# A change to a kernel

A Trainium2 kernel in raw Bass. Each change is traced through the code before it is run; then its result is given, and at the end why.

## The inputs

From the reference program:

~~~python
kernel_name = 'mk_xattn_ffn_d1_seqx_r4_c5d6ed'
~~~

The reference program's inputs, by name, type and shape:

~~~text
x: float32 [4, 512, 256]
ctx_1024: float32 [4, 512, 256]
L0_xattn_wq: float32 [256, 256]
L0_xattn_bq: float32 [256]
L0_xattn_wk: float32 [256, 256]
L0_xattn_bk: float32 [256]
L0_xattn_wv: float32 [256, 256]
L0_xattn_bv: float32 [256]
L0_xattn_wo: float32 [256, 256]
L0_xattn_bo: float32 [256]
L0_ffn_positions: int32 [256]
L0_ffn_theta: float32 [32]
L0_ffn_gamma1: float32 [256]
L0_ffn_gamma2: float32 [256]
L0_ffn_q_w: float32 [256, 1024]
L0_ffn_q_b: float32 [1024]
L0_ffn_k_w: float32 [256, 1024]
L0_ffn_k_b: float32 [1024]
L0_ffn_v_w: float32 [256, 1024]
L0_ffn_v_b: float32 [1024]
L0_ffn_o_w: float32 [1024, 256]
L0_ffn_o_b: float32 [256]
L0_ffn_router_w: float32 [256, 31]
L0_ffn_router_b: float32 [31]
L0_ffn_sh_w1: float32 [256, 256]
L0_ffn_sh_b1: float32 [256]
L0_ffn_sh_w2: float32 [256, 256]
L0_ffn_sh_b2: float32 [256]
L0_ffn_re_w1: float32 [31, 256, 256]
L0_ffn_re_b1: float32 [31, 256]
L0_ffn_re_w2: float32 [31, 256, 256]
L0_ffn_re_b2: float32 [31, 256]
~~~

## The kernel

This version passes the check below. Parts that the changes do not touch are left out, as marked.

~~~python
from contextlib import ExitStack
import numpy as np
import concourse.bass as bass
from concourse import mybir
from concourse.alu_op_type import AluOpType as ALU
F32 = mybir.dt.float32
F32R = mybir.dt.float32r
BF16 = mybir.dt.bfloat16
I32 = mybir.dt.int32
U32 = mybir.dt.uint32
ACT = mybir.ActivationFunctionType
AX = mybir.AxisListType
P = 128
B, S, D = 4, 512, 256
# ... lines 15 to 18 left out
H = 16
D1 = D // H
D2 = 64
W2 = H * D2
QUADS = B * H // 4
# ... lines 24 to 26 left out
NT = (TOK * TOPK + E * (P - 1)) // P
# ... lines 28 to 30 left out
TWO_PI = 2 * np.pi
# ... lines 32 to 49 left out
    def sb(self, name, shape, dt=F32):
        return self.stack.enter_context(self.nc.sbuf_tensor(f"{self.tag}_{name}", shape, dt))
    def ps(self, name, cols=512):
        return self.stack.enter_context(self.nc.psum_tensor(f"{self.tag}_{name}", [P, cols], F32))
    def sem(self, name):
        self.sems.append(self.nc.alloc_semaphore(f"{self.tag}_{name}"))
        return self.sems[-1]
# ... lines 57 to 79 left out
def project1(nc, c, t):
    a = Alloc(nc, "p1")
    with a.stack:
# ... lines 83 to 90 left out
        high, low = c.rot[:, :, 0, :].bitcast(F32R), c.rot[:, :, 1, :].bitcast(F32R)
# ... lines 92 to 100 left out
        qk_mul, qk_full, split, v_mul, v_full = (a.sem(n) for n in ("qk_mul", "qk_full", "split", "v_mul", "v_full"))
# ... lines 102 to 118 left out
        def _(sp):
# ... lines 120 to 128 left out
            for u in range(4 * B):
                b, is_q, m = u // 4, u % 4 >= 2, u % 2
                sp.wait_ge(split, u + 1)
                dst = (t["qs1"] if is_q else t["ks1"])[b * H + 8 * m:b * H + 8 * m + 8]
                parts = [(high, 0), (low, D1), (high, 2 * D1)] if is_q else [(high, 0), (high, D1), (low, 2 * D1)]
                for src, row in parts:
                    sp.dma_start(dst[:, row:row + D1, :], src[:, u % 4, :].bitcast(F32)).then_inc(stack_out[u % 4], 16)
# ... lines 136 to 144 left out
        def _(act):
# ... lines 146 to 149 left out
            act.dma_start(bv[:, :], t["L0_xattn_bv"].to_broadcast([P, D])).then_inc(w_in, 16)
            act.wait_ge(w_in, 16 * 6)
            act.activation(bq4[:, :], bq[:, :], ACT.Copy, scale=SCALE).then_inc(bq_scaled, 1)
# ... lines 153 to 157 left out
            def unit(u):
                is_q, m = u % 4 >= 2, u % 2
                act.wait_ge(qk_mul, u + 1)
                if u >= 4:
                    act.wait_ge(split, u - 3)
                if u == 2:
                    act.wait_ge(bq_scaled, 1)
                act.activation(full[:, u % 4, :], qb[u % 2][:, :], ACT.Identity,
                               bias=(bq4 if is_q else bk)[:, m:m + 1], scale=SCALE if is_q else 1.0).then_inc(qk_full, 1)
# ... lines 167 to 183 left out
            for table, scaled in ((c.sin, c.sin_q), (c.cos, c.cos_q)):
                act.activation(scaled[:, :], table[:, :], ACT.Copy, scale=D2 ** -0.5)
        @block.tensor
        def _(pe):
            def turn(src, banks, b, copied, turned):
                for k in range(DC):
# ... lines 190 to 192 left out
                    for s in range(SB):
                        mm = pe.transpose(banks[n % 2][:, P * s:P * s + P], src[:, SB * b + s, P * k:P * k + P],
                                          c.ident[:, :])
                    mm.then_inc(turned, 1)
            def unit(u, w, src):
# ... lines 198 to 200 left out
                for k in range(DC):
                    mm = pe.matmul(qb[u % 2][:, :], w[:, k, P * m:P * m + P], src[:, k, S * b:S * b + S],
# ... lines 203 to 232 left out
        def _(dve):
            def angles():
# ... lines 235 to 241 left out
                for i, quarter in enumerate((0.0, 0.25)):
                    tr = turn[:, i, :]
                    steps = [lambda: dve.tensor_scalar(whole[:, :], angle[:, :], 1.0 / TWO_PI, quarter, ALU.mult, ALU.add),
# ... lines 245 to 253 left out
                    for s in steps:
# ... lines 255 to 273 left out
            def parts(u):
# ... lines 275 to 279 left out
                dve.tensor_sub(low[:, u % 4, :], full[:, u % 4, :], high[:, u % 4, :].bitcast(F32)).then_inc(split, 1)
# ... lines 281 to 295 left out
                    dve.wait_ge(x_turned, n + 1)
                    dve.tensor_copy(xT[:, k, S * b:S * b + S], tb[2 + n % 2][:, :]).then_inc(x_copied, 1)
                if b + 1 < B:
                    norm(b + 1)
                parts(4 * b + 2)
                parts(4 * b + 3)
def attention(nc, c, t, two):
    a = Alloc(nc, "a2" if two else "a1")
    stacks_q, stacks_k, values_d, out_d, sums_d = (
        t["qs2" if two else "qs1"], t["ks2" if two else "ks1"], t["vs2" if two else "vs1"], t["o2" if two else "o1"],
        t["s2"])
# ... lines 307 to 313 stand in the diff
    KS = D2 if two else SP1
    SLOTS = 8
    OUTS = 2 if two else 1
    with a.stack:
        qa = a.sb("qa", [P, SLOTS, S], F32R) if two else None
# ... lines 319 to 325 stand in the diff
        junk = a.sb("junk", [P, 10 * P], BF16)
        mx = a.sb("mx", [P, 2, SB])
        mxr = a.sb("mxr", [P, 2, SB], F32R)
        ones = a.sb("ones", [P, 32]) if two else None
        part = a.sb("part", [P, 8, S - P]) if two else None
        osb = a.sb("osb", [P, 2, S])
        ssb = a.sb("ssb", [P, S]) if two else None
        sc = [a.ps("sc0"), a.ps("sc1")]
        sc.append(sc[0] if two else a.ps("sc2"))
        mrow = a.ps("mrow")
        st = a.ps("st", 1536)
        ob = a.ps("ob")
        sums = a.ps("sums") if two else None
        loaded = [a.sem(f"loaded{i}") for i in range(8)]
# ... lines 340 to 346 stand in the diff
        first_in, inverted = a.sem("first_in"), a.sem("inverted")
        rec = a.sb("rec", [P, EARLY * S * H // P]) if two else None
        block = a.stack.enter_context(nc.Block())
        def ge(eng, sem, it, per_pass, const):
            if not isinstance(it, int):
                assert PEELED * per_pass + const > 0
                eng.wait_ge(sem, per_pass * it + const)
            elif per_pass * it + const > 0:
                eng.wait_ge(sem, per_pass * it + const)
        def steps(eng, step, last, end=PASSES):
            for s in range(8 * PEELED):
                step(s // 8, s % 8)
            with eng.Fori(PEELED, end) as it:
                for r in range(8):
                    step(it, r)
            for s in range(8 * end, last + 1):
                step(s // 8, s % 8)
        def there(it, r):
            return not isinstance(it, int) or 0 <= 8 * it + r < HEADS
        @block.sync
        def _(sp):
            def load_stacks(it, j):
# ... lines 369 to 377 stand in the diff
                        sp.dma_start(km[0:SP1, r, :].bitcast(F32), stacks_k[8 * it + r]).then_inc(loaded[r], 16)
                        sp.dma_start(qm[KR:KR + 1, r, :].bitcast(F32), zero[:, :]).then_inc(loaded[r], 16)
            def load_values(it, j):
                ge(sp, pv_done, it, 8, 4 * j - 4)
                src = values_d[2 * it + j].rearrange("(kb p) d -> p kb d", p=P)
                if two:
                    sp.dma_start(vals[:, j % 2, :, :, :].rearrange("p kb h d -> p kb (h d)"), src).then_inc(v_loaded[j % 2], 16)
                else:
                    for kb in range(SB):
                        sp.dma_start(vals[:, j % 2, kb, :, 0:D1], src[:, kb, :].rearrange("p (h d) -> p h d", h=4))\
                          .then_inc(v_loaded[j % 2], 16)
# ... lines 389 to 400 left out
            def next_stage():
                if two:
                    for sl in range(2):
                        sp.wait_ge(s_stored[sl], 16 * EARLY * SB // 2)
# ... lines 405 to 408 left out
                for sl in range(2):
                    sp.wait_ge(stored[sl], 16 * SB // 2)
                for m in range(DC):
                    heads = out_d[2 * m:2 * m + 2].rearrange("q h d n -> (q h) d n")
                    sp.dma_start(c.rT[:, 0, m, :], heads[:, D1:D1 + 1, :].to_broadcast([8, D1, S])).then_inc(first_in, 16)
                    sp.dma_start(c.oT[:, 0, m, :], heads[:, 0:D1, :]).then_inc(first_in, 16)
                sp.dma_start(c.wo[:, :, :], t["L0_xattn_wo"].rearrange("(k p) n -> p k n", p=P)).then_inc(c.small_in, 16)
                sp.dma_start(c.bo[:, :], t["L0_xattn_bo"].to_broadcast([P, D])).then_inc(c.small_in, 16)
                sp.dma_start(c.g1[:, :], t["L0_ffn_gamma1"].to_broadcast([P, D])).then_inc(c.small_in, 16)
                sp.dma_start(c.bqk[:, 0, :], t["L0_ffn_q_b"]).then_inc(c.small_in, 16)
                sp.dma_start(c.bqk[:, 1, :], t["L0_ffn_k_b"]).then_inc(c.small_in, 16)
                sp.dma_start(c.bv[:, :], t["L0_ffn_v_b"]).then_inc(c.small_in, 16)
                sp.dma_start(c.x[:, 0, :, :], t["x"][0].rearrange("(s p) d -> p s d", p=P)).then_inc(c.small_in, 16)
            def inputs_stored(batches):
                if two:
                    for i in range(4):
                        sp.wait_ge(c.u_out[i], 64 * 2 * batches)
                    for i in range(2):
                        sp.wait_ge(c.v2_out[i], 16 * 2 * batches)
                    return
                for i in range(4):
                    sp.wait_ge(c.stack_out[i], 16 * 3 * batches)
                for n in range(2 * batches):
                    if n >= 2 * batches - 4:
                        sp.wait_ge(c.v1_out[n % 4], 32 * (n // 4 + 1))
            if not two:
                sp.wait_ge(c.rows1, 4)
            inputs_stored(PEELED * 8 // H)
            for n in range(2 * PEELED):
                load_stacks(n // 2, n % 2)
                if n == 0:
                    sp.wait_ge(set_up, 4)
                if n >= 3:
                    store_quad(0, n - 3)
                if n:
                    load_values((n - 1) // 2, (n - 1) % 2)
            if two:
                load_experts(0, E - 4 * (PASSES - PEELED))
            inputs_stored(B)
            if two:
                sp.dma_start(c.w1[:, :, DC * FF:], t["L0_ffn_re_b1"]).then_inc(c.w1_in, 16)
            with sp.Fori(PEELED, PASSES) as it:
                for j in range(2):
# ... lines 452 to 454 left out
                    if two:
                        load_experts(4 * it + (E - 4 * PASSES) + 2 * j, 2)
            load_values(PASSES - 1, 1)
            next_stage()
            for n in range(2 * PASSES - 3, 2 * PASSES):
                if two and n == 2 * PASSES - 1:
                    sp.wait_ge(inverted, 1)
                    sp.dma_start(t["r2"][0:EARLY * SB].rearrange("q h n -> (q h n)").rearrange("(p n) -> p n", p=P), rec[:, :])\
                      .then_inc(c.r2_out, 16)
                store_quad(n // 2, n % 2)
            for sl in range(2):
                sp.wait_ge(stored[sl], 16 * PASSES * OUTS)
                if two:
                    sp.wait_ge(s_stored[sl], 16 * PASSES)
        @block.gpsimd
        def _(pool):
# ... lines 471 to 480 stand in the diff
            def select(cols):
                pool.nop(nofuse=True)
                return pool.affine_select(out=cols, in_=cols, compare_op=ALU.is_ge, fill=0.0, base=0,
                                          pattern=[[0, cols.shape[1]], [1, P]], channel_multiplier=-1)
            def step(it, r):
                if there(it, r - 2):
                    h = r - 2
                    for n, (lo, hi) in enumerate(((0, P), (S, S + P), (KCOL[3], KCOL[2] + P))):
                        ge(pool, exp_done, it, 24, 3 * h + n + 1)
                        select(probs[:, h % 8, lo:hi].rearrange("p (b n) -> p b n", n=P)).then_inc(masked, 1)
                    if two:
                        ge(pool, masked, it, 24, 3 * h + 3)
                        acc = part[:, h % 8, :]
                        pool.tensor_tensor(acc, probs[:, h % 8, P:S], probs[:, h % 8, KCOL[1]:KCOL[1] + KLEN[1]], ALU.add)\
                            .then_inc(summed, 1)
                        for n, kb in enumerate((2, 3)):
                            ge(pool, summed, it, 24, 3 * h + n + 1)
                            rest = part[:, h % 8, P * (kb - 1):S - P]
                            pool.tensor_tensor(rest, rest, probs[:, h % 8, KCOL[kb]:KCOL[kb] + KLEN[kb]], ALU.add)\
                                .then_inc(summed, 1)
            steps(pool, step, HEADS + 1)
# ... lines 502 to 506 left out
        def _(pe):
            def score(out, sl, qb, n):
                q, k = slice(P * qb, P * qb + P), slice(0, n)
                if two:
                    pe.matmul(out, qa[:, sl, q], ka[:, sl, k], start=True, stop=False)
                return pe.matmul(out, qm[:, sl, q], km[:, sl, k], start=not two, stop=True)
            def shifted(sl, kb, half):
                out = st[:, KCOL[kb]:KCOL[kb] + KLEN[kb]]
                k, q = slice(P * kb, P * kb + P), slice(P * kb, S)
                if two and half == 0:
                    pe.matmul(out, ka[:, sl, k], qa[:, sl, q], start=True, stop=False)
                if half == 1:
                    return pe.matmul(out, km[:, sl, k], qm[:, sl, q], start=not two, stop=True)
            def values(n, j, it, kb):
                for hh in range(2 if two else 4):
                    hq = 2 * (j // 2) + hh if two else hh
                    M = D2 if two else 32
                    mm = pe.matmul(ob[M * hh:M * hh + M, P * kb:S], vals[:, n % 2, kb, hq, :],
                                   probs[:, (4 * n + hq) % 8, KCOL[kb]:KCOL[kb] + KLEN[kb]],
                                   start=(kb == 0), stop=(kb == (2 if two else 3)), tile_position=(0, M * hh))
                return mm
            def step(it, r):
                new, old, mid, late = there(it, r), there(it, r - 2), there(it, r - 1), there(it, r - 6)
                h, sl, osl = r - 2, r % SLOTS, (r - 2) % SLOTS
# ... lines 531 to 538 stand in the diff
                    score(sc[0][:, :], sl, 3, S).then_inc(scored, 1)
                    if not two:
                        ge(pe, reduced, it, 24, 3 * r - 1)
                        score(sc[2][:, 0:2 * P], sl, 1, 2 * P).then_inc(scored, 1)
                if old:
                    ge(pe, row_set, it, 8, r - 1)
                    ge(pe, exp_done, it, 24, 3 * (h - 1) + 1)
                    shifted(osl, 0, 0)
                    shifted(osl, 0, 1).then_inc(st_done, 1)
                    ge(pe, exp_done, it, 24, 3 * (h - 1) + 2)
                    shifted(osl, 1, 0)
                    shifted(osl, 1, 1)
                    shifted(osl, 3, 0)
                if late:
# ... lines 553 to 555 left out
                    if two:
                        ge(pe, masked, it, 24, 3 * (4 * n + 2 * (j // 2) + 2))
# ... lines 558 to 560 left out
                    else:
                        ge(pe, masked, it, 24, 3 * (4 * n + 4) - (0 if j else 2))
# ... lines 563 to 571 left out
                if late:
                    if two:
                        mm = values(n, j, it, kbs[1])
                        if j == 3:
                            ge(pe, summed, it, 24, 3 * (4 * n + 4))
                            ge(pe, s_copied, it, 2, n)
                            for hq in range(4):
                                pe.matmul(sums[32 * hq:32 * hq + 32, 0:P], ones[:, :], probs[:, (4 * n + hq) % 8, 0:P],
                                          start=True, stop=True, tile_position=(0, 32 * hq))
                            for hq in range(4):
                                mm = pe.matmul(sums[32 * hq:32 * hq + 32, P:S], ones[:, :], part[:, (4 * n + hq) % 8, :],
# ... lines 583 to 591 left out
                if new:
                    if two:
                        ge(pe, reduced, it, 24, 3 * r + 1)
                        score(sc[2][:, 0:2 * P], sl, 1, 2 * P).then_inc(scored, 1)
                    ge(pe, reduced, it, 24, 3 * r)
                    score(sc[1][:, 0:3 * P], sl, 2, 3 * P)
                    score(sc[1][:, 3 * P:S], sl, 0, P).then_inc(scored, 1)
                if old:
                    ge(pe, exp_done, it, 24, 3 * h)
                    shifted(osl, 2, 0)
                    shifted(osl, 2, 1).then_inc(st_done, 1)
            pe.wait_ge(set_up, 4)
            if two:
                pe.wait_ge(rows_set, 3)
            else:
                pe.wait_ge(c.rows1, 4)
# ... lines 608 to 626 stand in the diff
                if there(it, r - 2):
                    exps(1)
                if there(it, r - 1):
                    h = r - 1
                    ge(act, turned, it, 8, h + 1)
                    act.activation(qm[KR:KR + 1, h % SLOTS, :], mrow[0:1, :], ACT.Copy).then_inc(row_set, 1)
                if there(it, r - 2):
                    exps(2)
                if not two and isinstance(it, int) and it == 1 and r < 3:
                    n = ("L0_ffn_q_w", "L0_ffn_k_w", "L0_ffn_v_w")[r]
                    act.dma_start(c.wqkv[:, r, :, :], t[n].rearrange("(k p) n -> p k n", p=P)).then_inc(c.wqkv_in, 16)
                p = r - 6
                if p % (4 // OUTS) == 4 // OUTS - 1 and there(it, p):
                    n = p // (4 // OUTS)
                    ge(act, pv_done, it, 8, p + 1)
                    ge(act, stored[n % 2], it, 16 * OUTS, 16 * (n // 2))
                    act.activation(osb[:, n % 2, :], ob[:, :], ACT.Copy).then_inc(o_copied, 1)
                    if two and n % 2 == 1:
                        n = n // 2
# ... lines 646 to 654 stand in the diff
                n = P * qb + P
                dve.nop(nofuse=True)
# ... lines 657 to 672 stand in the diff
                    ge(dve, scored, it, 24, 3 * r + 3)
                    largest(it, r, sc[1][:, 0:3 * P], 2)
                    largest(it, r, sc[1][:, 3 * P:S], 0).then_inc(reduced, 1)
                    ge(dve, reduced, it, 24, 3 * r + 3)
                    ge(dve, turned, it, 8, r - 1)
                    dve.tensor_copy(mxr[:, r % 2, :], mx[:, r % 2, :]).then_inc(maxed, 1)
            if two:
# ... lines 680 to 687 stand in the diff
            else:
                for m in range(DC):
                    dve.reciprocal(c.rT[:, 0, m, :], c.rT[:, 0, m, :]).then_inc(inverted, 1)
class Tally:
    def __init__(self, sem):
        self.sem, self.n = sem, 0
    def add(self, instruction, by=1):
        self.n += by
        instruction.then_inc(self.sem, by)
        return self.n
def inverse_root(dve, r, cols, tick, rooted, n):
# ... lines 699 to 710 left out
def project2(nc, c, t):
    a = Alloc(nc, "p2")
    with a.stack:
        oT, rT, x, wo, bo, g1, bqk, bv = c.oT, c.rT, c.x, c.wo, c.bo, c.g1, c.bqk, c.bv
        srec = a.sb("srec", [(B - 1) * H, S])
# ... lines 716 to 726 left out
        bvp, ones = a.sb("bvp", [33, W2], F32R), a.sb("ones", [33, P], F32R)
        prod = c.wqkv[:, 0:2, :, :].rearrange("p i k (m n) -> p i (k m) n", n=S)
        ROT = 4
        rot, roth = c.rot, c.roth
        vout = c.vout[:, :].rearrange("p (n d) -> p n d", n=2)
        op = [a.ps("op0"), a.ps("op1")]
        vb = [a.ps("vb0"), a.ps("vb1")]
        ub = [a.ps(f"ub{i}") for i in range(4)]
        s_in, r_out, small_in = a.sem("s_in"), a.sem("r_out"), c.small_in
        o_in = [a.sem(f"o_in{i}") for i in range(B)]
        x_in = [a.sem(f"x_in{i}") for i in range(B)]
        srec_done, xb_done = a.sem("srec_done"), a.sem("xb_done")
        projected, x1_done, xn_done, root_asked, rooted, squared = (a.sem(n) for n in (
            "projected", "x1_done", "xn_done", "root_asked", "rooted", "squared"))
        t_done, h_copied, parts_done, split_h, split_l = (a.sem(n) for n in (
            "t_done", "h_copied", "parts_done", "split_h", "split_l"))
# ... lines 743 to 748 stand in the diff
        block = a.stack.enter_context(nc.Block())
        UNITS = 8
        def flat(x):
            return x.rearrange("p i d -> p (i d)")
        @block.sync
        def _(sp):
            sp.dma_start(srec[:, :], t["o1"][SB:, :, D1, :].rearrange("q h n -> (q h) n")).then_inc(s_in, 16)
            def load(b):
                if b >= 2:
                    sp.wait_ge(projected, SB * (b - 1))
                    sp.wait_ge(x1_done, SB * (b - 1))
                sp.dma_start(x[:, b % 2, :, :], t["x"][b].rearrange("(s p) d -> p s d", p=P)).then_inc(x_in[b], 16)
                for m in range(DC):
                    q = SB * b + 2 * m
                    sp.dma_start(oT[:, b % 2, m, :], t["o1"][q:q + 2, :, 0:D1, :].rearrange("q h d n -> (q h) d n")).then_inc(o_in[b], 16)
                    if b == 1 and m == 0:
                        sp.wait_ge(srec_done, 1)
                        sp.dma_start(t["r1"][SB:].rearrange("q h n -> (q h) n"), srec[:, :]).then_inc(r_out, 16)
                        sp.wait_ge(r_out, 16)
                    heads = t["r1"][q:q + 2].rearrange("q h (o n) -> (q h) o n", o=1)
                    sp.dma_start(rT[:, b % 2, m, :], heads.to_broadcast([8, D1, S])).then_inc(o_in[b], 16)
            def store(b):
                sp.wait_ge(xn_done, SB * (b + 1))
                for src, name in ((x1, "x1"), (xn, "xn")):
                    sp.dma_start(t[name][SB * b:SB * b + SB].rearrange("s p d -> p s d"), src[:, b % 2, :, :])\
                      .then_inc(r_st[b % 2], 16)
# ... lines 775 to 785 stand in the diff
                if b + 2 < B:
                    load(b + 2)
                for u in range(UNITS * b, UNITS * b + UNITS):
                    if u:
                        store_unit(u - 1)
                    if u % 2 == 0:
                        continue
                    i = u // 2
                    sp.wait_ge(v_full, 2 * (i + 1))
                    sp.dma_start(t["vs2"][SB * b:SB * b + SB, P * (i % SB):P * (i % SB) + P, :].rearrange("g p d -> p g d"),
                                 vout[:, i % 2, :].rearrange("p (g d) -> p g d", g=4)).then_inc(v_out[i % 2], 16)
# ... lines 797 to 802 stand in the diff
        def _(act):
            def high_weight(i):
                act.activation(wh[i][:, :, :], c.wqkv[:, i, :, :], ACT.Copy).then_inc(split_h, 1)
            def aside(b, n):
                cols = slice(SB * b, SB * b + SB)
                if n == 3:
                    act.wait_ge(root_asked, 2 * b + 1)
                    act.activation(r1[:, 1, cols], r1[:, 0, cols], ACT.Sqrt).then_inc(rooted, 1)
                if n == 4:
                    act.wait_ge(shifted, b + 1)
                    if b >= 2:
                        act.wait_ge(r_st[b % 2], 32 * (b // 2))
                    for i in range(SB):
                        m = SB * b + i
                        act.activation(xn[:, b % 2, i, :], x1[:, b % 2, i, :], ACT.Identity, bias=shift[:, m:m + 1],
                                       scale=r1[:, 3, m:m + 1]).then_inc(xf_done, 1)
# ... lines 819 to 837 left out
            def rotated_high(u):
                if u >= ROT:
                    act.wait_ge(u_out[u % ROT], 64 * (u // ROT))
                for half in range(2):
                    act.wait_ge(rotated, 2 * u + half + 1)
                    act.activation(roth[:, u % ROT, half, :], rot[:, u % ROT, half, :], ACT.Copy).then_inc(rot_high, 1)
# ... lines 844 to 860 left out
        def _(pe):
# ... lines 862 to 886 left out
                    cols = slice(2 * P * g + P * half, 2 * P * g + P * half + P)
                    bank = ub[2 * (u % 2) + half]
                    n = 0
                    for k in range(DC):
                        for wt, xt in ((wh[i], xh), (wh[i], xlo), (wl[i], xh)):
                            mm = pe.matmul(bank[:, :], wt[:, k, cols], xt[:, k, b % 2, :], start=(n == 0), stop=(n == 5))
                            n += 1
                mm.then_inc(unit_done, 1)
            def value_half(n):
                i, half = n // 2, n % 2
                b, cols = i // SB, slice(S * half, S * half + S)
# ... lines 898 to 904 stand in the diff
                for k in range(DC):
                    for xt, wt in ((xh, wh[2]), (xh, wl[2]), (xlo, wh[2])):
                        mm = pe.matmul(vb[half][:, :], xt[:, k, b % 2, toks], wt[:, k, cols], start=False,
                                       stop=(k == DC - 1 and wt is wh[2] and xt is xlo))
                mm.then_inc(v_mul, 1)
            outputs(0)
            turn(0)
            for b in range(B):
                pe.wait_ge(parts_done, DC * (b + 1))
                for n in range(UNITS):
                    unit(UNITS * b + n)
# ... lines 916 to 921 left out
        def _(pool):
# ... lines 923 to 934 left out
            def unit(u):
                if u >= ROT:
                    pool.wait_ge(u_out[u % ROT], 64 * (u // ROT))
                for half, op in ((0, ALU.subtract), (1, ALU.add)):
                    pool.wait_ge(prods, 4 * u + 2 * half + 2)
                    pool.tensor_tensor(rot[:, u % ROT, half, :], prod[:, u % 2, 2 * half, :], prod[:, u % 2, 2 * half + 1, :], op)\
                        .then_inc(rotated, 1)
            def low_weight(i):
                pool.wait_ge(split_h, i + 1)
                pool.tensor_tensor(wl[i][:, :, :], c.wqkv[:, i, :, :], wh[i][:, :, :].bitcast(F32), ALU.subtract).then_inc(split_l, 1)
# ... lines 945 to 950 stand in the diff
            for b in range(B):
                for n in range(UNITS):
                    unit(UNITS * b + n)
                    if b + 1 < B:
                        aside(b + 1, n)
        @block.vector
        def _(dve):
            tick = Tally(tick_s)
            def aside(b, n):
                cols = slice(SB * b, SB * b + SB)
# ... lines 961 to 996 left out
            def unit(u):
                g, is_k = u % UNITS // 2, u % 2
                dve.wait_ge(unit_done, u + 1)
                cos, sin = (c.cos, c.sin) if is_k else (c.cos_q, c.sin_q)
                for n, (half, table) in enumerate(((0, cos), (1, sin), (0, sin), (1, cos))):
                    if u >= 2:
                        dve.wait_ge(rotated, 2 * (u - 2) + n // 2 + 1)
                    dve.scalar_tensor_tensor(out=prod[:, u % 2, n, :], in0=ub[2 * (u % 2) + half][:, :],
                                             scalar=bqk[:, is_k, 2 * g + half:2 * g + half + 1], in1=table[:, :],
                                             op0=ALU.add, op1=ALU.mult).then_inc(prods, 1)
            def rotated_low(u):
                for half in range(2):
                    dve.wait_ge(rot_high, 2 * u + half + 1)
# ... lines 1010 to 1018 stand in the diff
            dve.wait_ge(s_in, 16)
            dve.reciprocal(srec[:, :], srec[:, :]).then_inc(srec_done, 1)
            for n in range(5, 7):
                aside(0, n)
            parts(0)
            for b in range(B):
                for n in range(UNITS):
                    if n == UNITS - 1 and b + 1 < B:
                        parts(b + 1)
                    if n == 6 and b + 1 < B:
# ... lines 1029 to 1035 left out
def mix(nc, c, t):
    a = Alloc(nc, "mx")
    with a.stack:
        CH = W2 // P
        RING = 5
        srec = a.sb("srec", [P, (B - EARLY) * H * S // P])
# ... lines 1042 to 1068 left out
        def _(sp):
# ... lines 1070 to 1073 left out
            def batch(b):
                for g in range(CH * b, CH * b + CH):
# ... lines 1076 to 1090 left out
                    for h in range(2):
                        sp.dma_start(rT[D2 * h:D2 * h + D2, g % RING, :],
                                     t["r2"][g // 2, 2 * (g % 2) + h:2 * (g % 2) + h + 1, :].to_broadcast([D2, S]))\
# ... lines 1094 to 1104 left out
        def _(act):
# ... lines 1106 to 1109 left out
            for dst, name in ((ob, "L0_ffn_o_b"), (g2, "L0_ffn_gamma2"), (sb2, "L0_ffn_sh_b2"), (rb, "L0_ffn_router_b")):
                act.dma_start(dst[:, :], t[name].to_broadcast([P, dst.shape[1]])).then_inc(small_in, 16)
# ... lines 1112 to 1211 left out
        def _(pool):
# ... lines 1213 to 1218 left out
            def scale(b):
# ... lines 1220 to 1224 left out
            for b in range(B):
                scale(b)
        @block.vector
        def _(dve):
# ... lines 1229 to 1248 left out
            def base(b):
                tiles = c.base[:, SB * b:SB * b + SB, :]
                dve.wait_ge(x1_in[b], 16)
                dve.tensor_tensor(tiles, tiles, sb2[:, :].rearrange("p (o d) -> p o d", o=1).to_broadcast([P, SB, D]), ALU.add)\
# ... lines 1253 to 1257 left out
            def logits(b):
                dve.wait_ge(l_mul, b + 1)
                dve.tensor_tensor(c.logits[:, SB * b:SB * b + SB, :],
                                  tp[0][:, 0:32 * SB].rearrange("p (i e) -> p i e", e=32)[:, :, 0:E],
                                  rb[:, :].rearrange("p (o e) -> p o e", o=1).to_broadcast([P, SB, E]), ALU.add).then_inc(l_done, 1)
# ... lines 1263 to 1277 left out
def route(nc, c, t):
    a = Alloc(nc, "rt")
    with a.stack:
# ... lines 1281 to 1298 left out
        upper, ones = a.sb("upper", [P, P], BF16), a.sb("ones", [P, P], BF16)
        hot_row, hot_tile = a.sb("hot_row", [P, 4, P], F32R), a.sb("hot_tile", [P, 4, NT], F32R)
        of_tile, cmp = a.sb("of_tile", [P, 1]), a.sb("cmp", [P, E])
        rank_b, count_b, ids_b, row_b = (a.ps(n) for n in ("rank", "count", "ids", "row"))
        set_up, numbers, exped, tick_s, member_done, ranked, hot_r, hot_t, hot_tp, placed = (a.sem(n) for n in (
            "set_up", "numbers", "exped", "tick", "member_done", "ranked", "hot_r", "hot_t", "hot_tp", "placed"))
# ... lines 1305 to 1308 left out
        def over_tiles(x, n=TILES):
            return x.rearrange("p (o e) -> p o e", o=1).to_broadcast([P, n, E])
        def over_experts(x):
            return x.rearrange("p (i o) -> p i o", o=1).to_broadcast([P, TILES, E])
# ... lines 1313 to 1319 left out
        def _(pool):
            pool.iota(e_no[:, :], pattern=[[1, E]], base=0, channel_multiplier=0).then_inc(set_up, 1)
            pool.iota(j_no[:, :], pattern=[[P, TILES]], base=0, channel_multiplier=0).then_inc(set_up, 1)
            pool.iota(t_no[:, :], pattern=[[P, TILES]], base=0, channel_multiplier=1).then_inc(set_up, 1)
            pool.iota(row_no[:, :], pattern=[[1, P]], base=0, channel_multiplier=0).then_inc(set_up, 1)
            pool.iota(p_no[:, :], pattern=[[0, 1]], base=0, channel_multiplier=1).then_inc(set_up, 1)
            for m in (upper[:, :], tri[:, :, :], ones[:, :]):
                pool.wait_ge(set_up, 5)
                pool.memset(m, 1.0).then_inc(set_up, 1)
            pool.wait_ge(set_up, 8)
            pool.affine_select(out=upper[:, :], in_=upper[:, :], compare_op=ALU.is_gt, fill=0.0, base=0,
                               pattern=[[1, P]], channel_multiplier=-1).then_inc(set_up, 1)
            pool.affine_select(out=tri[:, :, :], in_=tri[:, :, :], compare_op=ALU.is_ge, fill=0.0, base=0,
                               pattern=[[1, E], [-1, E]], channel_multiplier=0).then_inc(set_up, 1)
# ... lines 1334 to 1344 left out
        def _(pe):
            pe.wait_ge(set_up, 10)
            pe.wait_ge(member_done, 1)
            pe.matmul(rank_b[:, 0:TILES * E], upper[:, :], member[:, :, :], start=True, stop=False)
            for i in range(TILES - 1):
                mm = pe.matmul(rank_b[:, E * (i + 1):E * TILES], ones[:, :], over_tiles(member[:, i, :], TILES - 1 - i),
                               start=False, stop=(i == TILES - 2))
            for i in range(TILES):
                mm = pe.matmul(count_b[:, 0:E], ones[:, :], member[:, i, :], start=(i == 0), stop=(i == TILES - 1))
# ... lines 1354 to 1362 left out
        def _(dve):
# ... lines 1364 to 1368 left out
            dve.wait_ge(set_up, 10)
            for dst, src in ((e_nof, e_no), (j_nof, j_no), (t_nof, t_no), (row_nof, row_no), (p_nof, p_no)):
                dve.tensor_copy(dst[:, :], src[:, :]).then_inc(numbers, 1)
# ... lines 1372 to 1390 left out
            then(dve.tensor_tensor(over[:, :, :], counts[:, :].rearrange("p (e o) -> p e o", o=1).to_broadcast([P, E, TILES]),
                                   j_nof[:, :].rearrange("p (o j) -> p o j", o=1).to_broadcast([P, E, TILES]), ALU.is_gt))
# ... lines 1393 to 1427 left out
def experts(nc, c, t):
    a = Alloc(nc, "ex")
    with a.stack:
        MC = FF // P
        PASSES = NT // 4
# ... lines 1433 to 1444 left out
        def ge(eng, sem, it, per_pass, const):
            if not isinstance(it, int):
                assert PEELED * per_pass + const > 0
                eng.wait_ge(sem, per_pass * it + const)
            elif per_pass * it + const > 0:
                eng.wait_ge(sem, per_pass * it + const)
        def steps(eng, step, last):
            for s in range(4 * PEELED):
                step(s // 4, s % 4)
            with eng.Fori(PEELED, PASSES) as it:
                for r in range(4):
                    step(it, r)
            for r in range(last + 1 - 4 * PASSES):
                step(PASSES, r)
        def there(it, r):
            return not isinstance(it, int) or 0 <= 4 * it + r < NT
        ye = t["ye"].rearrange("(p n) d -> n p d", n=NT)
        @block.gpsimd
        def _(pool):
            def step(it, r):
                sl = r % 4
                ge(pool, turned, it, 4, r - 3)
                pool.tensor_copy(idc[:, sl:sl + 1], c.ids[:, bass.ds(4 * it + r, 1)]).then_inc(id_set, 1)
                ge(pool, id_set, it, 4, r + 1)
                pool.nop(nofuse=True)
                pool.indirect_dma_start(out=xg[:, sl, :], out_offset=None, in_=t["an"],
                                        in_offset=bass.IndirectOffsetOnAxis(ap=idc[:, sl:sl + 1], axis=0)).then_inc(gathered[sl], 16)
            steps(pool, step, NT - 1)
        @block.sync
        def _(sp):
            def step(it, r):
                ge(sp, y_copied, it, 4, r + 1)
                sp.dma_start(ye[4 * it + r], y[:, r % 4, :]).then_inc(stored[r % 4], 16)
            steps(sp, step, NT - 1)
# ... lines 1479 to 1481 left out
        def _(pe):
            def step(it, r):
                if there(it, r):
                    sl = r % 4
                    ge(pe, gathered[sl], it, 16, 16)
                    ge(pe, x_copied, it, 4, r - 1)
                    for k in range(DC):
                        mm = pe.transpose(tb[r % 2][:, P * k:P * k + P], xg[:, sl, P * k:P * k + P], c.ident[:, :])
                    mm.then_inc(turned, 1)
                if there(it, r - 1):
# ... lines 1492 to 1500 left out
                if there(it, r - 2):
# ... lines 1502 to 1510 left out
            steps(pe, step, NT + 1)
        @block.scalar
        def _(act):
            def step(it, r):
                if there(it, r - 1):
# ... lines 1516 to 1522 left out
                if there(it, r - 2):
# ... lines 1524 to 1527 left out
            steps(act, step, NT + 1)
        @block.vector
        def _(dve):
            def step(it, r):
# ... lines 1532 to 1537 left out
            steps(dve, step, NT - 1)
def combine(nc, c, t, out):
    a = Alloc(nc, "cb")
    with a.stack:
# ... lines 1542 to 1548 left out
        summed, out_s, b2_in, tick_s, gate_ready, g_turned, g_copied, b_mul = (a.sem(n) for n in (
            "summed", "out", "b2_in", "tick", "gate_ready", "g_turned", "g_copied", "b_mul"))
# ... lines 1551 to 1553 left out
        def _(pool):
            for i in range(TILES):
                if i >= RING:
                    pool.wait_ge(summed, ADDS * (i - RING + 1))
# ... lines 1558 to 1562 left out
        def _(pe):
# ... lines 1564 to 1571 left out
            for i in range(TILES):
                pe.wait_ge(g_copied, i // SB + 1)
                if i >= 2:
                    pe.wait_ge(summed, ADDS * (i - 2) + 1)
# ... lines 1576 to 1582 left out
        def _(dve):
            tick = Tally(tick_s)
            for k in range(TOPK):
                gates = c.gates[:, :, k:k + 1].to_broadcast([P, TILES, E])
# ... lines 1587 to 1590 left out
            for i in range(TILES):
                dve.wait_ge(b_mul, i + 1)
                dve.tensor_add(c.base[:, i, :], c.base[:, i, :], bb[i % 2][:, 0:D]).then_inc(summed, 1)
                dve.wait_ge(gathered[i % RING], 16 * TOPK * (i // RING + 1))
                for k in range(TOPK):
                    dve.wait_ge(summed, ADDS * i + k + 1)
                    dve.scalar_tensor_tensor(out=c.base[:, i, :], in0=y[:, i % RING, k, :], scalar=c.gates[:, i, k:k + 1],
                                             in1=c.base[:, i, :], op0=ALU.mult, op1=ALU.add).then_inc(summed, 1)
        @block.sync
        def _(sp):
            sp.dma_start(b2[:, :], t["L0_ffn_re_b2"]).then_inc(b2_in, 16)
            for i in range(TILES):
                sp.wait_ge(summed, ADDS * (i + 1))
                sp.dma_start(out[i // SB, P * (i % SB):P * (i % SB) + P, :], c.base[:, i, :]).then_inc(out_s, 16)
            sp.wait_ge(out_s, 16 * TILES)
NAMES = ["x", "ctx_1024", "L0_xattn_wq", "L0_xattn_bq", "L0_xattn_wk", "L0_xattn_bk", "L0_xattn_wv",
         "L0_xattn_bv", "L0_xattn_wo", "L0_xattn_bo", "L0_ffn_theta", "L0_ffn_gamma1", "L0_ffn_gamma2",
         "L0_ffn_q_w", "L0_ffn_q_b", "L0_ffn_k_w", "L0_ffn_k_b", "L0_ffn_v_w", "L0_ffn_v_b", "L0_ffn_o_w",
         "L0_ffn_o_b", "L0_ffn_router_w", "L0_ffn_router_b", "L0_ffn_sh_w1", "L0_ffn_sh_b1", "L0_ffn_sh_w2",
         "L0_ffn_sh_b2", "L0_ffn_re_w1", "L0_ffn_re_b1", "L0_ffn_re_w2", "L0_ffn_re_b2"]
def program(nc, t, out):
    def scratch(name, shape, dt=F32):
        t[name] = nc.dram_tensor(name, shape, dt).ap()
    scratch("qs1", (B * H, SP1, S))
# ... lines 1615 to 1621 stand in the diff
    scratch("s2", (QUADS, 4, S))
    scratch("r2", (QUADS, 4, S))
    scratch("an", (TOK, D))
    scratch("ye", (P * NT, D))
    scratch("r1", (QUADS, 4, S))
    scratch("x1", (TILES, P, D))
    scratch("xn", (TILES, P, D))
    c = Alloc(nc, "keep")
    c.keep = c
    with c.stack:
        c.w1_loads = 2 * (1 + 2 * (B * H // 8 - 2)) + 1
# ... lines 1633 to 1640 left out
        with rope.stack:
            c.cos, c.sin, c.cos_q, c.sin_q = (rope.sb(n, [P, S]) for n in ("cos", "sin", "cos_q", "sin_q"))
            c.oT = rope.sb("oT", [P, 2, DC, S])
            c.rot, c.roth = rope.sb("rot", [P, 4, 2, S]), rope.sb("roth", [P, 4, 2, S], F32R)
# ... lines 1645 to 1670 left out
def kernel(**inputs):
# ... lines 1672 to 1676 left out
    for n in ("L0_ffn_q_w", "L0_ffn_k_w", "L0_ffn_q_b", "L0_ffn_k_b"):
        w = x[n].reshape(-1, 4, 4, D2 // 2, 2)
# ... lines 1679 to 1694 left out
~~~

## The check

Each version is built for the chip and then run in the instruction-level simulator with its race detector on. The run must end, and the outputs must be finite and agree with the reference within bounds. A version can fail by a data race, a semaphore race, a deadlock, NaN or inf, wrong values, a read of memory that it has not written, or a refusal by the build. The simulator fills memory that was never written with NaN and refuses most reads of bytes that still belong to an earlier tile.

## Change 1, to the kernel above

~~~diff
--- before.py
+++ after.py
@@ -307,7 +307,7 @@
     HEADS = B * H
     PASSES = HEADS // 8
     PEELED = 2
-    NLOAD = 3
+    NLOAD = 4 if two else 3
     NV = 1 if two else SB
     KR = 64
     ROWS = P
@@ -319,7 +319,6 @@
         ka = a.sb("ka", [P, SLOTS, S], F32R) if two else None
         qm = a.sb("qm", [ROWS, SLOTS, S], F32R) if two else c.qm1
         km = a.sb("km", [ROWS, SLOTS, S], F32R) if two else c.km1
-        keep_q = a.sb("keep_q", [P, 1]) if two else None
         zero = None if two else c.zero
         vals = a.sb("vals", [P, 2, SB, 4, D2 if two else 32])
         probs = a.sb("probs", [P, 8, PCOLS])
@@ -340,7 +339,7 @@
         v_loaded = [a.sem(f"v_loaded{i}") for i in range(2)]
         stored = [a.sem(f"stored{i}") for i in range(2)]
         s_stored = [a.sem(f"s_stored{i}") for i in range(2)]
-        rows_set, masked, summed, split_dve, split_act = (a.sem(n) for n in ("rows_set", "masked", "summed", "split_dve", "split_act"))
+        rows_set, masked, summed = (a.sem(n) for n in ("rows_set", "masked", "summed"))
         set_up, scored, reduced, maxed, turned, row_set, st_done, exp_done = (a.sem(n) for n in (
             "set_up", "scored", "reduced", "maxed", "turned", "row_set", "st_done", "exp_done"))
         pv_done, o_copied, s_copied = (a.sem(n) for n in ("pv_done", "o_copied", "s_copied"))
@@ -369,9 +368,12 @@
                 for r in range(4 * j, 4 * j + 4):
                     if two:
                         ge(sp, st_done, it, 24, 3 * (r - SLOTS) + 3)
-                        sp.dma_start(qa[:, r % SLOTS, :].bitcast(F32), stacks_q[8 * it + r]).then_inc(loaded[r], 16)
-                        sp.dma_start(ka[0:D2, r % SLOTS, :].bitcast(F32), stacks_k[8 * it + r][0:D2, :]).then_inc(loaded[r], 16)
-                        sp.dma_start(km[0:D2, r % SLOTS, :].bitcast(F32), stacks_k[8 * it + r][D2:P, :]).then_inc(loaded[r], 16)
+                        head_q, head_k = stacks_q[8 * it + r], stacks_k[8 * it + r]
+                        sp.dma_start(qa[:, r % SLOTS, :].bitcast(F32), head_q[0:P, :]).then_inc(loaded[r], 16)
+                        sp.dma_start(qm[0:KR + 1, r % SLOTS, :].bitcast(F32), head_q[D2:P + 1, :]).then_inc(loaded[r], 16)
+                        sp.dma_start(ka[:, r % SLOTS, :].bitcast(F32), head_k[0:D2, :].rearrange("(o d) n -> o d n", o=1)
+                                     .to_broadcast([2, D2, S])).then_inc(loaded[r], 16)
+                        sp.dma_start(km[0:D2, r % SLOTS, :].bitcast(F32), head_k[D2:P, :]).then_inc(loaded[r], 16)
                     else:
                         ge(sp, st_done, it, 24, 3 * (r - 8) + 3)
                         sp.dma_start(qm[0:SP1, r, :].bitcast(F32), stacks_q[8 * it + r]).then_inc(loaded[r], 16)
@@ -471,10 +473,7 @@
             if two:
                 pool.memset(qm[KR:ROWS, :, :].bitcast(F32), 0.0).then_inc(set_up, 1)
                 pool.wait_ge(set_up, 1)
-                pool.memset(keep_q[:, :], 0.0).then_inc(set_up, 1)
-                pool.memset(ones[:, :], 1.0).then_inc(set_up, 1)
-                pool.wait_ge(set_up, 3)
-                pool.memset(keep_q[0:D2, :], 1.0).then_inc(set_up, 1)
+                pool.memset(ones[:, :], 1.0).then_inc(set_up, 3)
             else:
                 pool.memset(vals[:, :, :, :, :], 1.0).then_inc(set_up, 4)
             pool.wait_ge(set_up, 4)
@@ -531,8 +530,6 @@
                 if new:
                     if two:
                         pe.wait_ge(loaded[r], 16 * NLOAD * (it + 1))
-                        ge(pe, split_dve, it, 8, r + 1)
-                        ge(pe, split_act, it, 8, r + 1)
                     else:
                         pe.wait_ge(loaded[r], 16 * NLOAD * (it + 1))
                     ge(pe, reduced, it, 24, 3 * r - (1 if two else 2))
@@ -608,19 +605,12 @@
             steps(pe, step, HEADS + 5)
         @block.scalar
         def _(act):
-            def split(it, r):
-                sl = r % SLOTS
-                act.wait_ge(loaded[r % 8], 16 * NLOAD * (it + r // 8 + 1))
-                act.activation(qm[0:KR + 1, sl, :], qa[0:KR + 1, sl, :].bitcast(F32), ACT.Identity, scale=keep_q[0:KR + 1, 0:1])\
-                   .then_inc(split_act, 1)
             def step(it, r):
                 def exps(u):
                     h = r - 2
                     ge(act, st_done, it, 24, 3 * h + u + 1)
                     lo, hi = S * u, min(S * u + S, PCOLS)
                     act.activation(probs[:, h % 8, lo:hi], st[:, lo:hi], ACT.Exp).then_inc(exp_done, 1)
-                if two and there(it, r + 1):
-                    split(it, r + 1)
                 if there(it, r - 2):
                     ge(act, pv_done, it, 8, 4 * ((r - 10) // 4) + 4)
                     exps(0)
@@ -646,9 +636,7 @@
                         ge(act, s_stored[(n - 1) % 2], it, 16, 16 * ((n - 1) // 2 + 1))
                         act.activation(ssb[:, :], sums[:, :], ACT.Copy).then_inc(s_copied, 1)
             act.wait_ge(set_up, 4)
-            if two:
-                split(0, 0)
-            steps(act, step, HEADS + 5, PASSES - 1 if two else PASSES)
+            steps(act, step, HEADS + 5, PASSES)
         @block.vector
         def _(dve):
             def largest(it, r, src, qb):
@@ -657,16 +645,10 @@
                 return dve.tensor_tensor_reduce(
                     out=junk[:, JUNK[qb]:JUNK[qb] + n], in0=src, in1=c.mask_qk[:, S - n:S], scale=1.0, scalar=-3e38,
                     op0=ALU.add, op1=ALU.max, accum_out=mx[:, r % 2, qb:qb + 1])
-            def split(it, r):
-                sl = r % SLOTS
-                dve.wait_ge(loaded[r % 8], 16 * NLOAD * (it + r // 8 + 1))
-                dve.tensor_copy(ka[D2:P, sl, :], ka[0:D2, sl, :].bitcast(F32)).then_inc(split_dve, 1)
             def step(it, r):
                 if there(it, r):
                     ge(dve, scored, it, 24, 3 * r + 1)
                     largest(it, r, sc[0][:, :], 3).then_inc(reduced, 1)
-                if two and there(it, r + 1):
-                    split(it, r + 1)
                 if there(it, r):
                     ge(dve, scored, it, 24, 3 * r + 2)
                     largest(it, r, sc[2][:, 0:2 * P], 1).then_inc(reduced, 1)
@@ -680,8 +662,7 @@
                 dve.memset(km[KR:ROWS, :, :].bitcast(F32), 0.0).then_inc(rows_set, 1)
                 dve.wait_ge(rows_set, 1)
                 dve.memset(km[KR:KR + 1, :, :].bitcast(F32), 1.0).then_inc(rows_set, 2)
-                split(0, 0)
-            steps(dve, step, HEADS - 1, PASSES - 1 if two else PASSES)
+            steps(dve, step, HEADS - 1, PASSES)
             dve.wait_ge(first_in, 16 if two else 32 * DC)
             if two:
                 dve.reciprocal(rec[:, :], rec[:, :]).then_inc(inverted, 1)
@@ -743,6 +724,7 @@
         rot_high, rot_low = a.sem("rot_high"), a.sem("rot_low")
         unit_done, prods, rotated = (a.sem(n) for n in ("unit_done", "prods", "rotated"))
         xf_done = a.sem("xf_done")
+        zeros, z_out = a.sb("zeros", [B * H, S]), a.sem("z_out")
         bias_set, shifted = a.sem("bias_set"), a.sem("shifted")
         v_mul, v_full, tick_s = a.sem("v_mul"), a.sem("v_full"), a.sem("tick")
         u_out, v_out, r_st = c.u_out, c.v2_out, c.resid_out
@@ -775,11 +757,13 @@
             def store_unit(u):
                 b, g, is_k = u // UNITS, u % UNITS // 2, u % 2
                 dst = t["ks2" if is_k else "qs2"][b * H + 4 * g:b * H + 4 * g + 4]
-                for done, src, row in ((rot_high, roth, 0), (rot_low, rot, D2)):
+                for done, src, row in ((rot_high, roth, 0 if is_k else D2), (rot_low, rot, D2 if is_k else 0)):
                     for half in range(2):
                         sp.wait_ge(done, 2 * u + half + 1)
                         sp.dma_start(dst[:, row + 32 * half:row + 32 * half + 32, :], src[:, u % ROT, half, :].bitcast(F32))\
                           .then_inc(u_out[u % ROT], 16)
+            sp.wait_ge(bias_set, 5)
+            sp.dma_start(t["qs2"][:, 2 * D2, :], zeros[:, :]).then_inc(z_out, 16)
             load(1)
             store(0)
             for b in range(B):
@@ -797,6 +781,7 @@
                 if b + 1 < B:
                     store(b + 1)
             store_unit(UNITS * B - 1)
+            sp.wait_ge(z_out, 16)
             for i in range(2):
                 sp.wait_ge(r_st[i], 16 * 2 * B // 2)
         @block.scalar
@@ -898,7 +883,7 @@
                 toks = slice(P * (i % SB), P * (i % SB) + P)
                 if n == 0:
                     pe.wait_ge(split_l, 3)
-                    pe.wait_ge(bias_set, 4)
+                    pe.wait_ge(bias_set, 5)
                 if n >= 2:
                     pe.wait_ge(v_full, n - 1)
                 pe.matmul(vb[half][:, :], ones[:, :], bvp[:, cols], start=True, stop=False)
@@ -945,6 +930,8 @@
             pool.memset(ones[:, :].bitcast(F32), 1.0).then_inc(bias_set, 1)
             pool.wait_ge(bias_set, 1)
             pool.memset(bvp[:, :].bitcast(F32), 0.0).then_inc(bias_set, 1)
+            pool.wait_ge(bias_set, 2)
+            pool.memset(zeros[:, :], 0.0).then_inc(bias_set, 1)
             aside(0, 1)
             for i in range(3):
                 low_weight(i)
@@ -1010,9 +997,9 @@
                     dve.tensor_sub(rot[:, u % ROT, half, :].bitcast(F32R), rot[:, u % ROT, half, :],
                                    roth[:, u % ROT, half, :].bitcast(F32)).then_inc(rot_low, 1)
             dve.wait_ge(small_in, 16 * 7)
-            dve.wait_ge(bias_set, 2)
+            dve.wait_ge(bias_set, 3)
             dve.tensor_copy(bvp[0:1, :], bv[:, :]).then_inc(bias_set, 1)
-            dve.wait_ge(bias_set, 3)
+            dve.wait_ge(bias_set, 4)
             dve.tensor_sub(bvp[32:33, :], bv[:, :], bvp[0:1, :].bitcast(F32)).then_inc(bias_set, 1)
             for n in range(2, 5):
                 aside(0, n)
@@ -1615,7 +1602,7 @@
     scratch("ks1", (B * H, SP1, S))
     scratch("vs1", (QUADS, S, 4 * D1))
     scratch("o1", (QUADS, 4, 32, S))
-    scratch("qs2", (B * H, 2 * D2, S))
+    scratch("qs2", (B * H, 2 * D2 + 1, S))
     scratch("ks2", (B * H, 2 * D2, S))
     scratch("vs2", (QUADS, S, 4 * D2))
     scratch("o2", (B * H // 2, 2 * D2, S))
~~~

### Trace

1. Hunks in the diff's order.
 - `NLOAD` becomes 4 for `two`.
 - `keep_q` is removed.
 - Semaphores `split_dve` and `split_act` are removed.
 - `load_stacks`: four DMAs per head, into `qa[0:128]`, `qm[0:65]`, `ka[0:128]` (broadcast) and `km[0:64]`.
 - Pool set-up: the `keep_q` memsets go; the `ones` memset now adds 3 to `set_up`.
 - PE drops the two split waits.
 - ScalarE and VectorE lose `split`; their loops end at `PASSES`.
 - project2: new `zeros` [64, 512] and `z_out`; q parts are stored low at rows 0..63 and high at 64..127; row 128 is stored from `zeros`.
 - project2: `bias_set` is renumbered 1 to 5.
 - `qs2` gets 129 rows.

2. Arithmetic of the new layout. Previously `qa` held high then low, `ka` held k-high twice, `qm` rows 0..63 held q-high times 1.0 with row 64 zeroed, and `km` rows 0..63 held k-low. Now `qa` holds low then high against k-high twice, giving the same sum. `head_q[D2:P + 1, :]` is rows 64..128: q-high in 64 rows, then the zero row, 65 rows into `qm[0:65]`. `store_unit` gives `roth` row D2 and `rot` row 0 for q, and 0 and D2 for k. The products are unchanged, so the layout is right.

3. Is the broadcast legal? `head_k[0:D2, :]` is [64, 512], viewed [1, 64, 512] and broadcast to [2, 64, 512], 65,536 elements; the destination `ka[:, slot, :]` is [128, 512], also 65,536. Partitions on the SBUF side come from dim 0 alone, and the repeated dimension is on the DRAM source. The Trainium skill page on DMA allows a source to repeat. No destination element is named twice.

4. `loaded` counts. Each head adds 4 x 16 = 64. PE waits 64 for it=0, 128 for it=1, and 512 for it=7. The next load to slot r waits `st_done` at 24*it + 3*(r-8) + 3: it=1, r=0 gives 3, which is head 0's last shifted matmul; it=4, r=3 gives 96-15+3=84, head 27's last. The previous batch must have arrived before PE reached that point, so an early completion of a new batch cannot fill an old count.

5. Reuse of `qm` row 64. Head h's `row_set` write by ScalarE precedes PE's `shifted`, through `ge(pe, row_set, ...)`, and `st_done` follows. The reload of head h+8 is therefore after both. The new head's row write waits for `turned`, which comes after the `maxed` and `scored` chain, so it cannot overtake the zero or the scores. In the steady state this row is ordered. The loss of `split_dve` and `split_act` is covered by `loaded`, since DMA is now the only filler of those bytes.

6. First trip of that row. In the second attention, Pool begins with
 `pool.memset(qm[KR:ROWS, :, :].bitcast(F32), 0.0).then_inc(set_up, 1)`,
 covering partitions 64..127 of all 8 slots. The new DMA is
 `sp.dma_start(qm[0:KR + 1, r % SLOTS, :].bitcast(F32), head_q[D2:P + 1, :])`,
 covering partitions 0..64. They share partition 64, 2 KiB per slot. Does any wait separate them?
 SP runs `inputs_stored(PEELED * 8 // H)`, i.e. batch count 1, which waits only on `c.u_out` >= 128 and `c.v2_out` >= 32. Those are project2's DMA increments. `c.rows1` is waited only under `if not two`. Then n=0 calls `load_stacks(0, 0)`; `ge(sp, st_done, 0, 24, 3 * (r - 8) + 3)` gives constants -21, -18, -15, -12, so no wait is emitted. Only afterwards comes `if n == 0: sp.wait_ge(set_up, 4)`.
 So heads 0..3 are loaded into `qm` partition 64 of slots 0..3 with nothing ordering them against Pool's memset. Heads 4..7 and later are loaded after `set_up` 4 and are ordered.

7. Could an older edge cover it? Before the change, `qm` rows were written by ScalarE's `split`, after `act.wait_ge(set_up, 4)`, and SP's early loads touched `qa`, `ka[0:D2]` and `km[0:D2]` only. `km`'s VectorE memsets begin at partition 64, disjoint from the DMA's 0..63. The wait was thus placed behind the first load harmlessly, and the move of the `qm` fill to SP puts a write ahead of it. Both engines enter the same `nc.Block()`; its entry orders neither against the other. The Trainium skill's overview states that engines are independent and synchronise only through semaphores. That both values are zero leaves the result right, but the two writes remain unordered. PE later waits for both, which orders its read with each but not the writes with one another.

8. project2's `bias_set`. Pool: `ones` ->1, wait 1, `bvp` ->2, wait 2, `zeros` ->3. VectorE waits 3, copies ->4, waits 4, subtracts ->5. PE waits 5; SP waits 5. Each value has one chain of increments. SP's wait comes before `load(1)`; VectorE's two steps before it need `small_in` 112, issued in attention, and Pool's memsets. No cycle through SP appears.

9. `zeros` covers 64 partitions x 512, the same as `qs2[:, 128, :]`, [64, 512]. Row 128 is disjoint from the unit stores. `sp.wait_ge(z_out, 16)` closes project2's SP stream, and the later `qs2` reads are issued from SP as well, so the zero row has landed before they start. `zeros` adds 2 KiB per partition to project2; its whole total cannot be formed here.

10. Set-up totals and loop ends. `set_up` is 1 then 4; ScalarE, PE and SP wait for 4. VectorE `steps` peels 16, loops 2..8, then `range(64, 64)` is empty. ScalarE ends with 64..69. Both loop counts match the remaining `there` guards.

11. Weighing. Layout, counts and project2 close. The one open access is `qm` partition 64, slots 0..3, in the second attention: Pool memset against SP load, missing an edge on every schedule. Equal values would hide it from a comparison, but the race detector looks at order. The forecast is a data race.

Verdict before the run: it fails with a data race (chance of passing: 6 in 100).

### Result

The version failed with a data race.

~~~text
RaceCondition: Single-core race (core 0)
WRITE(a2_qm) without proper synchronization with prior op WRITE(a2_qm) which is Pool instruction #303, but this WRITE is only synchronized with Pool instructions through #302. The current op is SDMA packets on HWDGE queue of SP (qSPDynamicHW) engines 0,1,2,3,4,5,6,7,8,9,10,11,12 (#530 on engine 0).
Prior Instruction I-5618 :  PL Memset out=[dt.float32@a2_qm_set+262144:[[4096, 64], [1, 4096]]] mode=Const constant=0  update:S[a2_set_up]++1
Current Instruction I-5168 :  SP DMACopy out=[dt.float32@a2_qm_set:[[4096, 65], [1, 512]]] in=[dt.float32@qs2_set+32768:[[512, 65], [1, 512]]] queue=qSPDynamicHW mode=Copy oob_is_err=True cce_op=AluOpType.bypass single_packet=False ant_dge_precooked=True  update:S[a2_loaded0]+=16
~~~

## Trying a fix

Step 6 found it. I-5618 (Pool #303) is the `a2_qm` memset, whose offset 262144 = 64 x 4096 starts at partition 64; I-5168 is head 0's 65-row load into slot 0, `loaded0`. The load needs `set_up` first; moving SP's existing wait ahead of `load_stacks` supplies it.

~~~diff
--- before.py
+++ after.py
@@ -438,7 +438,7 @@
             inputs_stored(PEELED * 8 // H)
             for n in range(2 * PEELED):
-                load_stacks(n // 2, n % 2)
                 if n == 0:
                     sp.wait_ge(set_up, 4)
+                load_stacks(n // 2, n % 2)
                 if n >= 3:
                     store_quad(0, n - 3)
~~~

All four early heads, and every later one, now load after Pool's `qm` memset. Pool's set-up waits only on its own `set_up` increments, so the earlier wait closes no cycle; in the first attention it guards `vals` as before. No count or space changes. The remaining risk is a second fault hidden behind this one, in the new loads or the longer loops, which steps 4, 5 and 10 make unlikely. Chance of passing: 90 in 100.

The patched version passed the check.

The run confirms that with SP's `set_up` wait ahead of `load_stacks` the check passes; the patched version was not run on a chip. The patch cures the fault with a real edge but adds more order than needed: in the second attention the first load also waits for the `ones` memset, and in the first attention for the `vals` memset. That overlap is given up. `sp.wait_ge(set_up, 1)` under `if two:` ahead of the first load, with the wait for 4 left where it was, should do.

## Why change 1 failed

The rule comes from the message: a DMA's write must be synchronised with another engine's prior write of the same bytes, even where both write the same value.

In the passing kernel's second attention ScalarE's `split` filled these `qm` rows after `act.wait_ge(set_up, 4)`, and the early loads avoided `qm`.

On a chip the missing edge should do no harm (not run): the shared bytes get zero from both writers, and PE waits for `set_up` and `loaded` before reading them.

The trace in hindsight. The forecast of a data race was right. Steps 6 and 7 decided it, and both hold. Step 5's clause that DMA is "the only filler of those bytes" is too wide: partition 64 of `qm` is also written by Pool's memset and by ScalarE's `row_set` copy. Step 9 says that the `z_out` wait closes project2's SP stream, but two `r_st` waits follow it; its conclusion stands. The patched version closes the open doubts on layout, `loaded` counts and the `bias_set` chain for the simulator only. Steps 4 and 5 lean on left-out PE lines for one of the three `st_done` increments per head (the first and the last are printed) and for the link from `maxed` to `turned`. Step 9 left project2's space total unformed; no fit problem appeared in the simulated builds.

To carry over. When a DMA takes over filling a buffer from a compute engine, compare its partition range with every set-up memset of that buffer. Where they overlap, check that a chain of waits orders the memset and the first load, since slot-reuse waits whose count is zero or negative emit nothing.
